# A change to a kernel

A Trainium2 kernel in Tile. Each change is traced through the code before it is run; then its result is given, and at the end why.

## The inputs

From the reference program:

~~~python
kernel_name = 'mk_gnn_ffn_d1_gnn_r8_61dbb5'
~~~

The reference program's inputs, by name, type and shape:

~~~text
x: float32 [1250, 512]
src: int32 [41250]
dst: int32 [41250]
L0_gnn_W1: float32 [128, 512]
L0_gnn_b1: float32 [128]
L0_gnn_W2: float32 [64, 128]
L0_gnn_b2: float32 [64]
L0_gnn_Wd1: float32 [128, 64]
L0_gnn_bd1: float32 [128]
L0_gnn_Wd2: float32 [256, 128]
L0_gnn_bd2: float32 [256]
L0_gnn_Wd3: float32 [512, 256]
L0_gnn_bd3: float32 [512]
L0_ffn_expert_weights: float32 [512, 2]
L0_ffn_expert_indices: int32 [512, 2]
L0_ffn_w1: float32 [8, 512, 256]
L0_ffn_w2: float32 [8, 256, 512]
~~~

## The kernel

This version passes the check below. Parts that the changes do not touch are left out, as marked.

~~~python
from contextlib import ExitStack
import concourse.bass as bass
import concourse.tile as tile
from concourse import mybir
from concourse.masks import make_identity
from concourse._compat import with_exitstack
F32 = mybir.dt.float32
F16 = mybir.dt.float16
BF16 = mybir.dt.bfloat16
U16 = mybir.dt.uint16
I32 = mybir.dt.int32
AF = mybir.ActivationFunctionType
OP = mybir.AluOpType
P = 128
LN_EPS = 1e-5
def kernel_body(tc, *args):
    nc = tc.nc
    with tc.tile_pool(name="flag", bufs=1) as pool:
        flag = pool.tile([1, 1], I32, name="flag")
        sorted_path(tc, flag, *args)
        missed = nc.values_load(flag[0:1, 0:1], min_val=0, max_val=1)
        with tc.If(missed == 1):
            general_path(tc, *args)
GN = 6
SL = 256
WIN = 896
GB = 8
SG = 16
LATE = 2
TW = 16
DBL = 384
# ... lines 32 to 54 left out
):
    nc = tc.nc
    N, D = x.shape
    E = src.shape[0]
    HID = W1T.shape[1]
    LAT = W2T.shape[1]
    D1 = Wd1T.shape[1]
    D2 = Wd2T.shape[1]
    NT = (N + P - 1) // P
    KD = D // P
    K2 = D2 // P
    TOK, TOPK = ew.shape
    TT = TOK // P
    NE, _, FF = w1.shape
    KF = FF // P
    assert HID == P and D1 == P and D == 512 and TOK == 512 and 2 * LAT == P
    NG = (N + GN - 1) // GN
    LASTG = (NG - 1) // SG * SG
    CG = (NG + 1) // 2
    NK = GN * NT
    HT = SL // P
    DS = 21
    NS = CG // DS
    assert HT == 2 and CG <= P and CG % DS == 0 and NT <= TW and GB * NK <= 512
    assert LATE * NT % 4 == 0 and NK % 4 == 0 and DBL % P == 0 and DBL % (SG * GN) == 0
    def rows(t):
        return min(P, N - t * P)
    NF = N // P
    chunks = [(c, min(512, N - c)) for c in range(0, N, 512)]
    WAHEAD = 3
    ctx.enter_context(tc.manual_schedule())
    const = ctx.enter_context(tc.tile_pool(name="const", bufs=1))
    big = ctx.enter_context(tc.tile_pool(name="big", bufs=1))
    wring = ctx.enter_context(tc.tile_pool(name="wring", bufs=WAHEAD))
    work = ctx.enter_context(tc.tile_pool(name="work", bufs=2))
    dram = ctx.enter_context(tc.tile_pool(name="dram", bufs=1, space=bass.MemoryType.DRAM))
    held = ctx.enter_context(tc.tile_pool(name="held", bufs=len(chunks), space=bass.MemoryType.PSUM))
    graph_only = ctx.enter_context(ExitStack())
    graph = graph_only.enter_context(tc.tile_pool(name="graph", bufs=1))
    ohp = graph_only.enter_context(tc.tile_pool(name="ohp", bufs=3))
    accs = graph_only.enter_context(tc.tile_pool(name="accs", bufs=2, space=bass.MemoryType.PSUM))
    mixed = graph_only.enter_context(tc.tile_pool(name="mixed", bufs=3, space=bass.MemoryType.PSUM))
    def held_bank(name):
        return held.tile([P, 512], F32, tag="held", name=name)
    def bank(name):
        return mixed.tile([P, 512], F32, tag="mixed", name=name)
    slope = (GN * E) // N
    half = WIN // 2
    last = E - WIN
    win = graph.tile([CG, 2, WIN], I32)
    rest = []
    for c in range(2):
        starts = [min(max(slope * (c * CG + p) - half, 0), last) for p in range(CG)]
        inner = [p for p in range(CG) if 0 < starts[p] < last]
        lo, hi = inner[0], inner[0] + len(inner) // 16 * 16
        cuts = sorted({0, lo, hi, inner[-1] + 1, CG})
        for a, b in zip(cuts[:-1], cuts[1:]):
            step = starts[a + 1] - starts[a] if b - a > 1 else 0
            assert all(starts[p] == starts[a] + step * (p - a) for p in range(a, b))
            piece = (
                win[a:b, c, :],
                bass.AP(tensor=dst.tensor, offset=dst.offset + starts[a], ap=[[step, b - a], [1, WIN]]),
            )
            if a == lo:
                nc.sync.dma_start(out=piece[0], in_=piece[1])
            else:
                rest.append(piece)
    for to, of in rest:
        nc.scalar.dma_start(out=to, in_=of)
    xs = big.tile([P, NT, D], F32)
    W1s = const.tile([P, KD, HID], F32)
    for t in range(NT):
        nc.sync.dma_start(out=xs[: rows(t), t, :], in_=x[t * P : t * P + rows(t)])
        if t == 0:
            nc.sync.dma_start(out=W1s, in_=W1T.rearrange("(k p) f -> p k f", p=P))
    W2s = const.tile([P, LAT], F32)
    nc.sync.dma_start(out=W2s, in_=W2T)
    Wd1s = const.tile([P, D1], F32)
    for k in range(2):
        nc.sync.dma_start(out=Wd1s[k * LAT : (k + 1) * LAT, :], in_=Wd1T)
    def column(a, n, name):
        t = const.tile([n, 1], F32, name=name)
        nc.sync.dma_start(out=t, in_=a.rearrange("(p o) -> p o", o=1))
        return t
    b1r = const.tile([1, HID], F32)
    nc.sync.dma_start(out=b1r, in_=b1.rearrange("(o f) -> o f", o=1))
    b2s = const.tile([P, 1], F32)
    bd1s = column(bd1, D1, "bd1s")
    bd2s = [column(bd2[k * P : (k + 1) * P], P, f"bd2s{k}") for k in range(K2)]
    gi = const.tile([CG, 2], F32)
    nc.gpsimd.iota(
        gi, pattern=[[CG, 2]], base=0, channel_multiplier=1, allow_small_or_imprecise_dtypes=True
    )
    iota_m = const.tile([P, P], F16)
    nc.gpsimd.iota(
        iota_m, pattern=[[1, P]], base=0, channel_multiplier=0, allow_small_or_imprecise_dtypes=True
    )
    iota_n = const.tile([P, GN, NT], F16)
    nc.gpsimd.iota(
        iota_n,
        pattern=[[TW, GN], [1, NT]],
        base=0,
        channel_multiplier=0,
        allow_small_or_imprecise_dtypes=True,
    )
    iota_n = iota_n.rearrange("p i t -> p (i t)")
    ident = const.tile([P, P], F32)
    make_identity(nc, ident)
    node0 = const.tile([CG, 2], F32)
    nc.vector.tensor_scalar(node0, gi, float(GN), None, op0=OP.mult)
    first = const.tile([CG, 2], F32)
    nc.vector.tensor_scalar(first, gi, float(slope), float(half), op0=OP.mult, op1=OP.subtract)
    nc.vector.tensor_scalar(first, first, 0.0, float(last), op0=OP.max, op1=OP.min)
    lead = const.tile([CG, 2, 2], F32)
    nc.vector.tensor_scalar(lead[:, 0, :], gi, -float(GN), None, op0=OP.mult)
    nc.vector.tensor_scalar(lead[:, 1, :], gi, -float(GN * TW), None, op0=OP.mult)
    ones16 = const.tile([P, 1], F16)
    nc.vector.memset(ones16, 1.0)
    ones = const.tile([P, 1], F32)
    nc.vector.memset(ones, 1.0)
    eps = const.tile([P, 1], F32)
    nc.vector.memset(eps, LN_EPS)
    warm = const.tile([P, 1], F32)
    nc.scalar.activation(warm, eps, AF.Sqrt)
    nc.vector.memset(b2s, 0.0)
    nc.sync.dma_start(out=b2s[:LAT], in_=b2.rearrange("(p o) -> p o", o=1))
    ident16 = const.tile([P, P], F16)
    nc.vector.tensor_copy(ident16, ident)
    identb = const.tile([P, P], BF16)
    nc.vector.tensor_copy(identb, ident)
    mv = const.tile([P, NT, 2], F32)
    dcol = const.tile([P, NT], F32)
    hs = graph.tile([P, NT, HID], F32)
    h2 = graph.tile([P, NT, LAT], F32)
    if NF < NT:
        edge = rows(NF) // 32 * 32
        nc.vector.memset(mv[edge:, NF, :], 1.0)
        nc.vector.memset(dcol[edge:, NF:], 1.0)
        nc.vector.memset(hs[edge:, NF, :], 0.0)
        nc.vector.memset(h2[edge:, NF, :], 0.0)
    lates = [graph.tile([P, SG, NK], F16, name=f"on1_{i}") for i in range(3)]
    for late in lates:
        nc.vector.memset(late, 0.0)
    iota_d = graph.tile([P, 2, HT * CG, GN], F16)
    for c in range(2):
        nc.vector.tensor_copy(
            iota_d[:, c], iota_m[:, :GN].unsqueeze(1).broadcast_to([P, HT * CG, GN])
        )
    nc.vector.memset(iota_d[:, 0, CG:, :LATE], -1.0)
    nc.vector.memset(iota_d[:, 1, CG:LASTG, :LATE], -1.0)
    less = const.tile([CG, 2], F32)
    begin = const.tile([CG, 2], I32)
    sg = graph.tile([CG, 2, SL], I32)
    dg = graph.tile([CG, 2, SL], I32)
    winh = win.bitcast(U16).rearrange("p c (w two) -> p c w two", two=2)
    for c in range(2):
        junk = graph.tile([CG, WIN], F16, tag="junk", name=f"junk{c}")
# ... lines 212 to 228 left out
        for a, to in ((dst, dg), (src, sg)):
# ... lines 230 to 235 left out
    PER = 512 // HID
    products = [held_bank(f"ph{j}") for j in range((NT + PER - 1) // PER)]
    def statistics(t):
        r = rows(t)
        st = work.tile([P, 6], F32, tag="st", name=f"st{t}")
        nc.vector.bn_stats(st[:r], xs[:r, t, :])
        nc.vector.bn_aggr(mv[:r, t, :], st[:r])
    xTs = {}
    def turned(t):
        r = rows(t)
        xc = work.tile([P, D], F32, tag="xc", name=f"xc{t}")
        nc.scalar.activation(xc[:r], xs[:r, t, :], AF.Identity, bias=mv[:r, t, 0:1], scale=-1.0)
        pt = bank(f"pt{t}").rearrange("p (k r) -> p k r", k=KD)
        for k in range(KD):
            nc.tensor.transpose(pt[:, k, :r], xc[:r, k * P : (k + 1) * P], ident[:r, :r])
        xTs[t] = work.tile([P, KD, P], F32, tag="xT", name=f"xT{t}")
        nc.scalar.copy(xTs[t][:, :, :r], pt[:, :, :r])
    def product(t):
        r = rows(t)
        xT = xTs.pop(t)
        to = products[t // PER][:r, (t % PER) * HID : (t % PER + 1) * HID]
        for k in range(KD):
            nc.tensor.matmul(to, xT[:, k, :r], W1s[:, k, :], start=(k == 0), stop=(k == KD - 1))
    keys_m = graph.tile([P, 2 * CG, HT, 4], F16)
    keys_n = graph.tile([P, 2 * CG, HT, 4], F16)
    keys_d = graph.tile([P, 2, HT * CG, 2], F16)
    def keys(c):
        def new(dt, name):
            return graph.tile([CG, SL], dt, tag=name, name=f"{name}{c}")
        key_d = new(F16, "key_d")
        nc.scalar.activation(key_d, dg[:, c, :], AF.Identity, bias=lead[:, 0, c : c + 1])
        scaled = new(F32, "scaled")
        nc.scalar.activation(
            scaled, dg[:, c, :], AF.Identity, bias=lead[:, 1, c : c + 1], scale=float(TW)
        )
        hi7 = new(I32, "hi7")
        nc.vector.tensor_single_scalar(hi7, sg[:, c, :], 7, op=OP.logical_shift_right)
        key_m = new(F16, "key_m")
        nc.vector.scalar_tensor_tensor(
            key_m, hi7, float(-P), sg[:, c, :], op0=OP.mult, op1=OP.add
        )
        key_n = new(F16, "key_n")
        nc.vector.tensor_tensor(key_n, scaled, hi7, op=OP.add)
        return key_m, key_n, key_d
    def turn_keys(c, key_m, key_n, key_d):
        for key, to, name, copy in (
            (key_m, keys_m, "m", nc.scalar.copy),
            (key_n, keys_n, "n", nc.scalar.copy if c else nc.vector.tensor_copy),
            (key_d, keys_d, "d", nc.scalar.copy),
        ):
            pk = bank(f"pk{name}{c}")
            for h in range(HT):
                nc.tensor.matmul(
                    pk[:, h * CG : (h + 1) * CG],
                    key[:, h * P : (h + 1) * P],
                    ident16[:CG, :CG],
                    start=True,
                    stop=True,
                )
            view = pk[:, : HT * CG]
            if name == "d":
                copy(to[:, c], view.unsqueeze(2).broadcast_to([P, HT * CG, 2]))
            else:
                view = view.rearrange("p (h g) -> p g h", h=HT)
                copy(to[:, c * CG : (c + 1) * CG], view.unsqueeze(3).broadcast_to([P, CG, HT, 4]))
    deg = const.tile([DS * GN, 2 * NS], F32)
    dinv = graph.tile([DS * GN, 2 * NS], F32)
    root = graph.tile([DS * GN, 2 * NS], F32)
    lines = dram.tile([2, 2 * CG * GN], F32, name="lines")
    drow = big.tile([P, N], F32)
    rrow = win.rearrange("p c w -> p (c w)").bitcast(F32)[0:1, :N]
    ohd = graph.tile([P, 2, CG * HT, GN], F16)
    def degree_rows(c):
        nc.vector.tensor_tensor(
            ohd[:, c].rearrange("p j (a f) -> p j a f", f=2),
            iota_d[:, c].rearrange("p j (a f) -> p j a f", f=2),
            keys_d[:, c].unsqueeze(2).broadcast_to([P, CG * HT, GN // 2, 2]),
            op=OP.is_equal,
        )
    def degree_sums():
        pd = bank("pd")
        for c in range(2):
            parts = ohd[:, c].rearrange("p (h s g) i -> p s h (g i)", g=DS, h=HT)
            for s in range(NS):
                for h in range(HT):
                    nc.tensor.matmul(
                        pd[: DS * GN, c * NS + s : c * NS + s + 1],
                        parts[:, s, h],
                        ones16,
                        start=(h == 0),
                        stop=(h == HT - 1),
                    )
        nc.scalar.copy(deg, pd[: DS * GN, : 2 * NS])
        nc.scalar.activation(root, deg, AF.Sqrt, bias=ones[: DS * GN])
    def degree_lines():
        nc.vector.reciprocal(dinv, root)
        line = lines[0]
        nc.sync.dma_start(out=line.rearrange("(s q) -> q s", q=DS * GN), in_=dinv)
        nc.sync.dma_start(out=lines[1].rearrange("(s q) -> q s", q=DS * GN), in_=root)
        nc.sync.dma_start(out=dcol[:, :NF], in_=line[: NF * P].rearrange("(t p) -> p t", p=P))
        if NF < NT:
            nc.sync.dma_start(
                out=dcol[: rows(NF), NF : NF + 1], in_=line[NF * P : N].rearrange("(p o) -> p o", o=1)
            )
        nc.sync.dma_start(out=rrow, in_=lines[1:2, :N])
        nc.sync.dma_start(
            out=drow, in_=bass.AP(tensor=line.tensor, offset=line.offset, ap=[[0, P], [1, N]])
        )
    cuts = []
    def cut(h, parts, name):
        r, n = h.shape[0], h.free_size()
        low = work.tile([P, 512], F32, tag="low32", name=f"low{name}")[:r, :n]
        low = low.rearrange("p (a b) -> p a b", b=h.shape[2])
        nc.scalar.copy(parts[0], h)
        def middle():
            nc.vector.tensor_sub(low, h, parts[0])
            nc.scalar.copy(parts[1], low)
        cuts.append(middle)
        cuts.append(lambda: nc.vector.tensor_sub(parts[2], low, parts[1]))
    def cut_on(n):
        for _ in range(min(n, len(cuts))):
            cuts.pop(0)()
    hp = [graph.tile([P, NT, HID], BF16, name=f"hp{i}") for i in range(3)]
    scale = const.tile([P, NT], F32)
    dcol2 = const.tile([P, NT], F32)
    sd = const.tile([P, NT], F32)
    def scales():
        nc.scalar.activation(sd, mv[:, :, 1], AF.Sqrt, bias=eps)
        nc.vector.reciprocal(scale, sd)
        nc.vector.scalar_tensor_tensor(scale, scale, -1.0, dcol, op0=OP.mult, op1=OP.mult)
        nc.vector.tensor_mul(dcol2, dcol, dcol)
    def scaled_parts(j):
        ts = range(j * PER, min(NT, (j + 1) * PER))
        for t in ts:
            r = rows(t)
            nc.scalar.mul(
                hs[:r, t, :],
                products[j][:r, (t - ts[0]) * HID : (t - ts[0] + 1) * HID],
                scale[:r, t : t + 1],
            )
        s = slice(ts[0], ts[-1] + 1)
        cut(hs[:, s, :], [q[:, s, :] for q in hp], f"h{j}")
    T = big.tile([P, NT, NG * GN], BF16)
    supers = [(g, min(SG, NG - g)) for g in range(0, NG, SG)]
    def onehot(to, iota, key):
        n = iota.shape[1]
        j = key.shape[1]
        nc.vector.tensor_tensor(
            to.rearrange("p j (a f) -> p j a f", f=4),
            iota.rearrange("p (a f) -> p a f", f=4).unsqueeze(1).broadcast_to([P, j, n // 4, 4]),
            key.unsqueeze(2).broadcast_to([P, j, n // 4, 4]),
            op=OP.is_equal,
        )
    def source_rows(g0, ng):
        om = ohp.tile([P, SG * HT, P], F16, tag="om", name=f"om{g0}")
        km = keys_m.rearrange("p g h f -> p (g h) f")
        onehot(om[:, : ng * HT], iota_m, km[:, g0 * HT : (g0 + ng) * HT])
        return om
    def target_rows(g0, ng):
        on0 = ohp.tile([P, SG, NK], F16, tag="on0", name=f"on0_{g0}")
        onehot(on0[:, :ng], iota_n, keys_n[:, g0 : g0 + ng, 0, :])
        on1 = lates[g0 // SG % len(lates)]
        n0 = LATE * NT if g0 < LASTG else 0
        onehot(on1[:, :ng, n0:], iota_n[:, n0:], keys_n[:, g0 : g0 + ng, 1, :])
        return on0, on1
    def count(g0, ng, oh, at):
        om, on0, on1 = oh
        acc = accs.tile([P, 512], F32, tag="acc", name=f"acc{g0}")
        for g in range(ng):
            n0 = g * NK
            nc.tensor.matmul(
                acc[:, n0 : n0 + NK], om[:, (at + g) * HT, :], on0[:, at + g, :], start=True, stop=False
            )
            nc.tensor.matmul(
                acc[:, n0 : n0 + NK],
                om[:, (at + g) * HT + 1, :],
                on1[:, at + g, :],
                start=False,
                stop=True,
            )
        nc.scalar.copy(
            T[:, :, g0 * GN : (g0 + ng) * GN],
            acc[:, : ng * NK].rearrange("p (d t) -> p t d", t=NT),
        )
    pieces = []
    def fill(n):
        for _ in range(min(n, len(pieces))):
            pieces.pop(0)()
    h1T = graph.tile([P, N], F32)
    h2hm = big.tile([P, NT, 2 * LAT], BF16)
    h2lo = big.tile([P, NT, LAT], BF16)
    def spread(ps, c, w, t, stationaries, start, stop):
        r = rows(t)
        lo, hi = max(c, t * P), min(c + w, t * P + r)
        whole = [(s, m, T[:r, t, c : c + w], 0, w) for s, m in stationaries]
        loops = []
        if hi > lo:
            loop = identb[:r, lo - t * P : hi - t * P]
            loops = [(s, m, loop, lo - c, hi - c) for s, m in stationaries]
        order = whole + loops if start else loops + whole[::-1]
        for i, (s, m, moving, a, b) in enumerate(order):
            nc.tensor.matmul(
                ps[:m, a:b],
                s[:r, t, :m],
                moving,
                start=start and i == 0,
                stop=stop and i == len(order) - 1,
            )
    def first_layer(c, w, between):
        box = {}
        def part(t):
            if t == 0:
                box["ps"] = bank(f"l1_{c}")
                nc.tensor.matmul(
                    box["ps"][:, :w], b1r, rrow[:, c : c + w], start=True, stop=False
                )
            spread(box["ps"], c, w, t, [(q, HID) for q in hp], False, t == NT - 1)
        def finish():
            nc.scalar.activation(h1T[:, c : c + w], box["ps"][:, :w], AF.Relu)
        def second():
            p2 = bank(f"p2_{c}")
            ts = range(c // P, (c + w + P - 1) // P)
            for t in ts:
                r = rows(t)
                j = (t - ts[0]) * LAT
                nc.tensor.matmul(
                    p2[:r, j : j + LAT], h1T[:, t * P : t * P + r], W2s, start=True, stop=True
                )
                nc.scalar.mul(h2[:r, t, :], p2[:r, j : j + LAT], dcol2[:r, t : t + 1])
            s = slice(ts[0], ts[-1] + 1)
            cut(h2[:, s, :], [h2hm[:, s, :LAT], h2hm[:, s, LAT:], h2lo[:, s, :]], f"g{c}")
        pieces.extend([lambda t=t: part(t) for t in range(NT)])
        pieces.append(finish)
        pieces.extend(between)
        pieces.append(second)
    sums = {}
    def second_parts(c, w, ts):
        def part(t):
            if t == 0:
                sums[c] = held_bank(f"l2_{c}")
            spread(sums[c], c, w, t, [(h2hm, 2 * LAT), (h2lo, LAT)], t == 0, t == NT - 1)
        return [lambda t=t: part(t) for t in ts]
    Wd2s = const.tile([P, D2], F32)
    Wd3s = const.tile([P, K2, D], F32)
    bd3s = const.tile([P, D], F32)
    ews = const.tile([P, TT, TOPK], F32)
    eis = const.tile([P, TT, TOPK], I32)
    expert_w = {}
    def load_expert(e):
        if e < NE:
            a = wring.tile([P, KD, FF], F32, tag="w1", name=f"w1_{e}")
            nc.sync.dma_start(out=a, in_=w1[e].rearrange("(k p) f -> p k f", p=P))
            b = wring.tile([P, KF, D], F32, tag="w2", name=f"w2_{e}")
            nc.sync.dma_start(out=b, in_=w2[e].rearrange("(k p) f -> p k f", p=P))
            expert_w[e] = (a, b)
    for t in range(2):
        statistics(t)
        turned(t)
    made_keys = keys(0)
    statistics(2)
    turn_keys(0, *made_keys)
    for t in range(2):
        product(t)
    made = {0: (source_rows(*supers[0]), *target_rows(*supers[0]))}
    made_keys = keys(1)
    late_keys = made_keys
    nc.sync.dma_start(out=Wd2s, in_=Wd2T)
    nc.sync.dma_start(out=Wd3s, in_=Wd3T.rearrange("(k p) f -> p k f", p=P))
    nc.sync.dma_start(
        out=bd3s, in_=bass.AP(tensor=bd3.tensor, offset=bd3.offset, ap=[[0, P], [1, D]])
    )
    nc.sync.dma_start(out=ews, in_=ew.rearrange("(t p) k -> p t k", p=P))
    nc.sync.dma_start(out=eis, in_=ei.rearrange("(t p) k -> p t k", p=P))
    def weights():
        for e in range(WAHEAD):
            load_expert(e)
    def both(f, *ts):
        return [lambda t=t: f(t) for t in ts]
    plan = {
        (0, 0): both(turned, 2) + [lambda: turn_keys(1, *late_keys)],
        (0, 2): both(statistics, 3),
        (0, 1): both(product, 2),
        (0, 3): both(statistics, 4) + both(degree_rows, 0, 1),
        (1, 0): [degree_sums] + both(turned, 3),
        (1, 2): [degree_lines] + both(statistics, 5),
        (1, 1): both(product, 3) + both(turned, 4),
        (1, 3): both(statistics, 6) + [weights],
        (2, 0): both(product, 4) + both(turned, 5),
        (2, 2): both(statistics, 7),
        (2, 1): both(product, 5) + both(turned, 6),
        (2, 3): both(statistics, 8, 9),
        (3, 0): both(product, 6) + both(turned, 7),
        (3, 2): [scales],
        (3, 1): both(product, 7) + both(turned, 8) + both(scaled_parts, 0),
        (4, 0): both(product, 8) + both(turned, 9) + both(scaled_parts, 1),
        (4, 1): both(product, 9) + both(scaled_parts, 2),
    }
    done = 0
    for k, (g0, ng) in enumerate(supers):
        om, on0, on1 = made.pop(k)
        for at in range(0, SG, GB):
            if k + 1 < len(supers):
                if at == 0:
                    ahead = (source_rows(*supers[k + 1]),)
                else:
                    made[k + 1] = (*ahead, *target_rows(*supers[k + 1]))
            if at < ng:
                count(g0 + at, min(GB, ng - at), (om, on0, on1), at)
            for step in plan.get((k, at // GB), ()):
                step()
            if k > 4:
                fill(3)
            cut_on(2)
            for step in plan.get((k, 2 + at // GB), ()):
                step()
        ready = min(N, (g0 + ng) * GN)
        if ready - done >= DBL and ready < N:
            first_layer(done, ready - done, [])
            done = ready
    begun = done // P
    c0, c1, c2 = chunks
    first_layer(done, N - done, second_parts(*c0, range(begun)))
    pieces.extend(second_parts(*c1, range(begun)))
    while pieces:
        fill(1)
        cut_on(1)
    cut_on(2)
    pieces.extend(second_parts(*c0, range(begun, NT)))
    pieces.extend(second_parts(*c1, range(begun, NT)))
    fill(NT - begun)
    graph_only.close()
    post = ctx.enter_context(tc.tile_pool(name="post", bufs=1))
    psum = ctx.enter_context(tc.tile_pool(name="psum", bufs=5, space=bass.MemoryType.PSUM))
    def bank(name):
        return psum.tile([P, 512], F32, tag="ps", name=name)
    covered = const.tile([DS * GN, 1], F32)
    for t in range(NT):
        r = rows(t)
        nc.vector.tensor_add(xs[:r, t, :], xs[:r, t, :], bd3s[:r])
    z, y1, y2 = {}, {}, {}
    def latent(c, w):
        u = work.tile([P, 512], F32, tag="u", name=f"u2_{c}")
        nc.vector.tensor_mul(u[:, :w], sums[c][:, :w], drow[:, c : c + w])
        z[c] = work.tile([P, 512], F32, tag="z", name=f"z{c}")
        nc.scalar.activation(z[c][:, :w], u[:, :w], AF.Identity, bias=b2s)
    def decode1(c, w):
        p1 = bank(f"pd1_{c}")
        nc.tensor.matmul(p1[:, :w], Wd1s, z[c][:, :w], start=True, stop=True)
        y1[c] = work.tile([P, 512], F32, tag="y1", name=f"y1_{c}")
        nc.scalar.activation(y1[c][:, :w], p1[:, :w], AF.Relu, bias=bd1s)
    def decode2(c, w):
        y2[c] = post.tile([P, K2, 512], F32, tag=f"y2_{c}", name=f"y2_{c}")
        for k in range(K2):
            p2 = bank(f"pd2_{c}_{k}")
            nc.tensor.matmul(
                p2[:, :w], Wd2s[:, k * P : (k + 1) * P], y1[c][:, :w], start=True, stop=True
            )
            nc.scalar.activation(y2[c][:, k, :w], p2[:, :w], AF.Relu, bias=bd2s[k])
    def decode3(c, t):
        r = rows(t)
# ... lines 596 to 607 left out
    x2T = post.tile([P, KD, TOK], F32)
    x2 = post.tile([P, TT, D], F32)
    mv2 = post.tile([P, TT, 2], F32)
    sd2 = post.tile([P, TT], F32)
    rs2 = post.tile([P, TT], F32)
    def second_stats(t):
        st = work.tile([P, 6], F32, tag="st", name=f"st2_{t}")
        nc.vector.bn_stats(st, xs[:, t, :])
        nc.vector.bn_aggr(mv2[:, t, :], st)
    def second_norm():
        nc.scalar.activation(sd2, mv2[:, :, 1], AF.Sqrt, bias=eps)
        nc.vector.reciprocal(rs2, sd2)
        for t in range(TT):
            nc.vector.tensor_scalar(
                x2[:, t, :],
                xs[:, t, :],
                mv2[:, t, 0:1],
                rs2[:, t : t + 1],
                op0=OP.subtract,
                op1=OP.mult,
            )
    def second_turn(t):
        pt = bank(f"qt{t}").rearrange("p (k r) -> p k r", k=KD)
        for k in range(KD):
            nc.tensor.transpose(pt[:, k, :], x2[:, t, k * P : (k + 1) * P], ident)
        nc.scalar.copy(x2T[:, :, t * P : (t + 1) * P], pt)
    eif = const.tile([P, TT * TOPK], F32)
    cw = const.tile([P, NE, TT], F32)
    def router():
        nc.vector.tensor_copy(eif, eis.rearrange("p t k -> p (t k)"))
        for e in range(NE):
            m = work.tile([P, TT, TOPK], F32, tag="cm", name=f"cm{e}")
# ... lines 640 to 648 left out
    def expert(e):
        hT = post.tile([P, KF, TOK], F32, tag=f"hT{e % 2}", name=f"hT{e}")
# ... lines 651 to 690 left out
    second_norm()
    decode1(*c1)
    fill(len(pieces))
    latent(*c2)
    decode2(*c1)
    router()
    decode1(*c2)
    for t in range(TT, 2 * TT):
        decode3(c1[0], t)
    for t in range(TT):
        second_turn(t)
    decode2(*c2)
    for t in range(2 * TT, NT):
        decode3(c2[0], t)
    hT = expert(0)
    for e in range(NE):
        ahead = expert(e + 1) if e + 1 < NE else None
        combine(e, hT)
        load_expert(e + WAHEAD)
        hT = ahead
    pc = bank("pc")
    nc.vector.tensor_reduce(covered, deg, mybir.AxisListType.X, OP.add)
    nc.tensor.matmul(pc[0:1, 0:1], covered, ones[: DS * GN], start=True, stop=True)
    nc.vector.tensor_scalar(flag, pc[0:1, 0:1], float(E), None, op0=OP.not_equal)
@with_exitstack
def general_path(
# ... lines 717 to 721 left out
    W1T: bass.AP,
    b1: bass.AP,
    W2T: bass.AP,
    b2: bass.AP,
    Wd1T: bass.AP,
    bd1: bass.AP,
    Wd2T: bass.AP,
    bd2: bass.AP,
    Wd3T: bass.AP,
    bd3: bass.AP,
# ... lines 732 to 736 left out
):
    nc = tc.nc
    N, D = x.shape
    E = src.shape[0]
    HID = W1T.shape[1]
    LAT = W2T.shape[1]
    D1 = Wd1T.shape[1]
    D2 = Wd2T.shape[1]
    NT = (N + P - 1) // P
    NPAD = NT * P
    KD = D // P
    K2 = D2 // P
    TOK, TOPK = ew.shape
    TT = TOK // P
    NE, _, FF = w1.shape
    KF = FF // P
    assert HID == P and D1 == P and D == 512 and TOK == 512
    def rows(t):
        return min(P, N - t * P)
    chunks = [(c, min(512, N - c)) for c in range(0, N, 512)]
    NB = 3
    WB = (N + NB - 1) // NB
    blocks = [(b * WB, min(WB, N - b * WB)) for b in range(NB)]
    WAHEAD = 3
    const = ctx.enter_context(tc.tile_pool(name="gconst", bufs=1))
    big = ctx.enter_context(tc.tile_pool(name="gbig", bufs=1))
    wring = ctx.enter_context(tc.tile_pool(name="gwring", bufs=WAHEAD))
    ohp = ctx.enter_context(tc.tile_pool(name="gohp", bufs=2))
    work = ctx.enter_context(tc.tile_pool(name="gwork", bufs=2))
    psum = ctx.enter_context(tc.tile_pool(name="gpsum", bufs=8, space=bass.MemoryType.PSUM))
    def bank(name):
        return psum.tile([P, 512], F32, tag="ps", name=name)
    EC = (E + P - 1) // P
# ... lines 770 to 772 left out
    edges_i = const.tile([P, 2, EC], I32)
# ... lines 774 to 786 left out
    iota = const.tile([P, NPAD], F16)
# ... lines 788 to 790 left out
    ident = const.tile([P, P], F32)
    make_identity(nc, ident)
    ones = const.tile([P, P], F32)
    nc.vector.memset(ones, 1.0)
    eps = const.tile([P, 1], F32)
    nc.vector.memset(eps, LN_EPS)
    edges = const.tile([P, 2, EC], F32)
    nc.vector.tensor_copy(edges, edges_i)
    xs = big.tile([P, NT, D], F32)
    NF = N // P
# ... lines 801 to 803 left out
    W1s = const.tile([P, KD, HID], F32)
    nc.scalar.dma_start(out=W1s, in_=W1T.rearrange("(k p) f -> p k f", p=P))
    W2s = const.tile([P, LAT], F32)
    nc.scalar.dma_start(out=W2s, in_=W2T)
    Wd1s = const.tile([LAT, D1], F32)
    nc.scalar.dma_start(out=Wd1s, in_=Wd1T)
    Wd2s = const.tile([P, D2], F32)
    nc.scalar.dma_start(out=Wd2s, in_=Wd2T)
    Wd3s = const.tile([P, K2, D], F32)
    nc.scalar.dma_start(out=Wd3s, in_=Wd3T.rearrange("(k p) f -> p k f", p=P))
    def column(a, n, name):
        t = const.tile([n, 1], F32, name=name)
        nc.scalar.dma_start(out=t, in_=a.rearrange("(p o) -> p o", o=1))
        return t
    b1s = column(b1, HID, "b1s")
    b2s = column(b2, LAT, "b2s")
    bd1s = column(bd1, D1, "bd1s")
    bd2s = [column(bd2[k * P : (k + 1) * P], P, f"bd2s{k}") for k in range(K2)]
    bd3s = const.tile([P, D], F32)
# ... lines 823 to 825 left out
    ews = const.tile([P, TT, TOPK], F32)
    nc.scalar.dma_start(out=ews, in_=ew.rearrange("(t p) k -> p t k", p=P))
    eis = const.tile([P, TT, TOPK], I32)
    nc.scalar.dma_start(out=eis, in_=ei.rearrange("(t p) k -> p t k", p=P))
    expert_w = {}
    def load_expert(e):
        if e < NE:
            a = wring.tile([P, KD, FF], F32, tag="w1", name=f"w1_{e}")
            nc.sync.dma_start(out=a, in_=w1[e].rearrange("(k p) f -> p k f", p=P))
            b = wring.tile([P, KF, D], F32, tag="w2", name=f"w2_{e}")
            nc.sync.dma_start(out=b, in_=w2[e].rearrange("(k p) f -> p k f", p=P))
            expert_w[e] = (a, b)
    for e in range(WAHEAD):
        load_expert(e)
    def normalised(t, r, name):
        st = work.tile([P, 6], F32, tag="st", name=f"{name}st{t}")
        nc.vector.bn_stats(st[:r], xs[:r, t, :])
        mv = work.tile([P, 2], F32, tag="mv", name=f"{name}mv{t}")
        nc.vector.bn_aggr(mv[:r], st[:r])
        sd = work.tile([P, 1], F32, tag="sd", name=f"{name}sd{t}")
        nc.scalar.activation(sd[:r], mv[:r, 1:2], AF.Sqrt, bias=eps[:r])
        rs = work.tile([P, 1], F32, tag="rs", name=f"{name}rs{t}")
        nc.vector.reciprocal(rs[:r], sd[:r])
        xn = work.tile([P, D], F32, tag="xn", name=f"{name}xn{t}")
# ... lines 850 to 853 left out
    def transposed(xn, r, to, name):
        pt = bank(name).rearrange("p (k r) -> p k r", k=KD)
        for k in range(KD):
            nc.tensor.transpose(pt[:, k, :r], xn[:r, k * P : (k + 1) * P], ident[:r, :r])
        nc.scalar.copy(to, pt[:, :, :r])
    hs = big.tile([P, NT, HID], F32)
    def first_product(t):
        r = rows(t)
        xn = normalised(t, r, "a")
        xT = work.tile([P, KD, P], F32, tag="xT", name=f"xT{t}")
        transposed(xn, r, xT[:, :, :r], f"pt{t}")
        ph = bank(f"ph{t}")
        for k in range(KD):
            nc.tensor.matmul(
                ph[:r, :HID], xT[:, k, :r], W1s[:, k, :], start=(k == 0), stop=(k == KD - 1)
            )
        nc.scalar.copy(hs[:r, t, :], ph[:r, :HID])
        nc.gpsimd.tensor_add(xs[:r, t, :], xs[:r, t, :], bd3s[:r])
    for t in range(NT):
        first_product(t)
    T = big.tile([P, NT, N], F32)
    nc.vector.memset(T, 0.0)
    with tc.For_i(0, EC, 1) as j:
        ohs = ohp.tile([P, NPAD], F16, name="ohs")
        nc.vector.tensor_scalar(ohs, iota, edges[:, 0, bass.ds(j, 1)], None, op0=OP.is_equal)
        ohd = ohp.tile([P, NPAD], F16, name="ohd")
# ... lines 880 to 887 left out
    degp = big.tile([P, NPAD], F32)
# ... lines 889 to 897 left out
    def inverse_root(to, ps, name):
        n = to.shape[1]
        sq = work.tile([P, 512], F32, tag="sq", name=name)
        nc.scalar.activation(sq[:, :n], ps[:, :n], AF.Sqrt)
        nc.vector.reciprocal(to, sq[:, :n])
    dcol = const.tile([P, NT], F32)
    pd = bank("pdcol")
# ... lines 905 to 909 left out
    drow = big.tile([P, N], F32)
    for c, w in chunks:
        pr = bank(f"pdrow{c}")
        nc.tensor.matmul(pr[:, :w], ones, degp[:, c : c + w], start=True, stop=True)
        inverse_root(drow[:, c : c + w], pr, f"sqr{c}")
    def spread(h, m, c, w, name):
        ps = bank(name)
        for t in range(NT):
            r = rows(t)
            nc.tensor.matmul(
                ps[:m, :w], h[:r, t, :m], T[:r, t, c : c + w], start=(t == 0), stop=(t == NT - 1)
            )
        u = work.tile([P, 512], F32, tag="u", name=f"u{name}")
        nc.vector.tensor_mul(u[:m, :w], ps[:m, :w], drow[:m, c : c + w])
        return u
# ... lines 925 to 927 left out
    h1T = big.tile([P, N], F32)
    h2 = big.tile([P, NT, LAT], F32)
# ... lines 930 to 941 left out
    eif = const.tile([P, TT * TOPK], F32)
    nc.vector.tensor_copy(eif, eis.rearrange("p t k -> p (t k)"))
    cw = const.tile([P, NE, TT], F32)
    for e in range(NE):
        m = work.tile([P, TT, TOPK], F32, tag="cm", name=f"cm{e}")
# ... lines 947 to 955 left out
    def decode(c, w):
        u = spread(h2, LAT, c, w, f"l2_{c}")
        zT = work.tile([LAT, 512], F32, tag="zT", name=f"zT{c}")
# ... lines 959 to 961 left out
        y1 = work.tile([P, 512], F32, tag="y1", name=f"y1_{c}")
        nc.scalar.activation(y1[:, :w], p1[:, :w], AF.Relu, bias=bd1s)
        y2 = work.tile([P, K2, 512], F32, tag="y2", name=f"y2_{c}")
# ... lines 965 to 984 left out
    x2T = big.tile([P, KD, TOK], F32)
    def second_norm():
        for t in range(TT):
            xn = normalised(t, P, "b")
            transposed(xn, P, x2T[:, :, t * P : (t + 1) * P], f"qt{t}")
    def expert(e):
        hT = work.tile([P, KF, TOK], F32, tag="hT", name=f"hT{e}")
# ... lines 992 to 1029 left out
_TRANSPOSED = {"L0_gnn_W1", "L0_gnn_W2", "L0_gnn_Wd1", "L0_gnn_Wd2", "L0_gnn_Wd3"}
_INS = [
# ... lines 1032 to 1036 left out
def kernel(**inputs):
# ... lines 1038 to 1044 left out
    for name in _INS:
# ... lines 1046 to 1048 left out
        args.append(
            nc.dram_tensor(f"in_{name}_dram", a.shape, _mybir.dt.from_np(a.dtype), kind="ExternalInput").ap()
        )
    shape = _np.shape(inputs["x"])
    args.append(nc.dram_tensor("out_dram", shape, _mybir.dt.float32, kind="ExternalOutput").ap())
# ... lines 1054 to 1058 left out
~~~

## The check

Each version is built for the chip and then run in the instruction-level simulator with its race detector on. The run must end, and the outputs must be finite and agree with the reference within bounds. A version can fail by a data race, a semaphore race, a deadlock, NaN or inf, wrong values, a read of memory that it has not written, or a refusal by the build. The simulator fills memory that was never written with NaN and refuses most reads of bytes that still belong to an earlier tile. Tile gives a tile its slot at its first write; tiles of one tag take their slots in the order in which the code first writes them, while other ready work may be reordered; a deadlock over slots is found when the kernel is built. The race detector takes semaphore waits and drains, with what follows from them, as order. Queue order serves between TensorE's matmuls and transposes, except in the row-tile case below; on another engine it does not order a compute instruction's write after an earlier compute instruction's read, whatever the distance. It also counts as data races, when nothing orders them, two engines on one PSUM bank and 32-partition quadrant, reads included; two matmuls from different row tiles of one tiling mode into one bank and quadrant; and two Pool instructions in which different Q7 cores both read or both write the same 16 partitions, the cores being counted from each operand's start partition. A wait on an engine's compute instruction covers its earlier compute instructions. Most reads of SBUF or PSUM bytes last written under another tensor's name are refused, padding included.

## Change 1, to the kernel above

~~~diff
--- before.py
+++ after.py
@@ -73,9 +73,7 @@
     CG = (NG + 1) // 2
     NK = GN * NT
     HT = SL // P
-    DS = 21
-    NS = CG // DS
-    assert HT == 2 and CG <= P and CG % DS == 0 and NT <= TW and GB * NK <= 512
+    assert HT == 2 and CG <= P and NT <= TW and GB * NK <= 512
     assert LATE * NT % 4 == 0 and NK % 4 == 0 and DBL % P == 0 and DBL % (SG * GN) == 0
     def rows(t):
         return min(P, N - t * P)
@@ -123,24 +121,13 @@
         nc.scalar.dma_start(out=to, in_=of)
     xs = big.tile([P, NT, D], F32)
     W1s = const.tile([P, KD, HID], F32)
-    for t in range(NT):
-        nc.sync.dma_start(out=xs[: rows(t), t, :], in_=x[t * P : t * P + rows(t)])
+    SOON = 5
+    def load_x(t, q):
+        q.dma_start(out=xs[: rows(t), t, :], in_=x[t * P : t * P + rows(t)])
+    for t in range(SOON):
+        load_x(t, nc.sync)
         if t == 0:
             nc.sync.dma_start(out=W1s, in_=W1T.rearrange("(k p) f -> p k f", p=P))
-    W2s = const.tile([P, LAT], F32)
-    nc.sync.dma_start(out=W2s, in_=W2T)
-    Wd1s = const.tile([P, D1], F32)
-    for k in range(2):
-        nc.sync.dma_start(out=Wd1s[k * LAT : (k + 1) * LAT, :], in_=Wd1T)
-    def column(a, n, name):
-        t = const.tile([n, 1], F32, name=name)
-        nc.sync.dma_start(out=t, in_=a.rearrange("(p o) -> p o", o=1))
-        return t
-    b1r = const.tile([1, HID], F32)
-    nc.sync.dma_start(out=b1r, in_=b1.rearrange("(o f) -> o f", o=1))
-    b2s = const.tile([P, 1], F32)
-    bd1s = column(bd1, D1, "bd1s")
-    bd2s = [column(bd2[k * P : (k + 1) * P], P, f"bd2s{k}") for k in range(K2)]
     gi = const.tile([CG, 2], F32)
     nc.gpsimd.iota(
         gi, pattern=[[CG, 2]], base=0, channel_multiplier=1, allow_small_or_imprecise_dtypes=True
@@ -176,13 +163,13 @@
     nc.vector.memset(eps, LN_EPS)
     warm = const.tile([P, 1], F32)
     nc.scalar.activation(warm, eps, AF.Sqrt)
-    nc.vector.memset(b2s, 0.0)
-    nc.sync.dma_start(out=b2s[:LAT], in_=b2.rearrange("(p o) -> p o", o=1))
     ident16 = const.tile([P, P], F16)
     nc.vector.tensor_copy(ident16, ident)
     identb = const.tile([P, P], BF16)
     nc.vector.tensor_copy(identb, ident)
     mv = const.tile([P, NT, 2], F32)
+    deg = const.tile([P, NT], F32)
+    root = const.tile([P, NT], F32)
     dcol = const.tile([P, NT], F32)
     hs = graph.tile([P, NT, HID], F32)
     h2 = graph.tile([P, NT, LAT], F32)
@@ -190,6 +177,8 @@
         edge = rows(NF) // 32 * 32
         nc.vector.memset(mv[edge:, NF, :], 1.0)
         nc.vector.memset(dcol[edge:, NF:], 1.0)
+        nc.vector.memset(root[edge:, NF:], 1.0)
+        nc.vector.memset(deg[edge:, NF:], 0.0)
         nc.vector.memset(hs[edge:, NF, :], 0.0)
         nc.vector.memset(h2[edge:, NF, :], 0.0)
     lates = [graph.tile([P, SG, NK], F16, name=f"on1_{i}") for i in range(3)]
@@ -268,6 +257,9 @@
         nc.scalar.activation(
             scaled, dg[:, c, :], AF.Identity, bias=lead[:, 1, c : c + 1], scale=float(TW)
         )
+        if c == 0:
+            for t in range(SOON, NT):
+                load_x(t, nc.scalar)
         hi7 = new(I32, "hi7")
         nc.vector.tensor_single_scalar(hi7, sg[:, c, :], 7, op=OP.logical_shift_right)
         key_m = new(F16, "key_m")
@@ -298,50 +290,53 @@
             else:
                 view = view.rearrange("p (h g) -> p g h", h=HT)
                 copy(to[:, c * CG : (c + 1) * CG], view.unsqueeze(3).broadcast_to([P, CG, HT, 4]))
-    deg = const.tile([DS * GN, 2 * NS], F32)
-    dinv = graph.tile([DS * GN, 2 * NS], F32)
-    root = graph.tile([DS * GN, 2 * NS], F32)
-    lines = dram.tile([2, 2 * CG * GN], F32, name="lines")
+    line = dram.tile([NT * P], F32, name="line")
     drow = big.tile([P, N], F32)
     rrow = win.rearrange("p c w -> p (c w)").bitcast(F32)[0:1, :N]
-    ohd = graph.tile([P, 2, CG * HT, GN], F16)
+    ohd = graph.tile([P, HT, 2 * CG, GN], F16)
     def degree_rows(c):
         nc.vector.tensor_tensor(
-            ohd[:, c].rearrange("p j (a f) -> p j a f", f=2),
-            iota_d[:, c].rearrange("p j (a f) -> p j a f", f=2),
-            keys_d[:, c].unsqueeze(2).broadcast_to([P, CG * HT, GN // 2, 2]),
+            ohd[:, :, c * CG : (c + 1) * CG].rearrange("p h g (a f) -> p h g a f", f=2),
+            iota_d[:, c].rearrange("p (h g) (a f) -> p h g a f", h=HT, f=2),
+            keys_d[:, c]
+            .rearrange("p (h g) f -> p h g f", h=HT)
+            .unsqueeze(3)
+            .broadcast_to([P, HT, CG, GN // 2, 2]),
             op=OP.is_equal,
         )
+    nodes = ohd.rearrange("p h g i -> p h (g i)")
     def degree_sums():
         pd = bank("pd")
-        for c in range(2):
-            parts = ohd[:, c].rearrange("p (h s g) i -> p s h (g i)", g=DS, h=HT)
-            for s in range(NS):
-                for h in range(HT):
-                    nc.tensor.matmul(
-                        pd[: DS * GN, c * NS + s : c * NS + s + 1],
-                        parts[:, s, h],
-                        ones16,
-                        start=(h == 0),
-                        stop=(h == HT - 1),
-                    )
-        nc.scalar.copy(deg, pd[: DS * GN, : 2 * NS])
-        nc.scalar.activation(root, deg, AF.Sqrt, bias=ones[: DS * GN])
-    def degree_lines():
-        nc.vector.reciprocal(dinv, root)
-        line = lines[0]
-        nc.sync.dma_start(out=line.rearrange("(s q) -> q s", q=DS * GN), in_=dinv)
-        nc.sync.dma_start(out=lines[1].rearrange("(s q) -> q s", q=DS * GN), in_=root)
-        nc.sync.dma_start(out=dcol[:, :NF], in_=line[: NF * P].rearrange("(t p) -> p t", p=P))
-        if NF < NT:
-            nc.sync.dma_start(
-                out=dcol[: rows(NF), NF : NF + 1], in_=line[NF * P : N].rearrange("(p o) -> p o", o=1)
-            )
-        nc.sync.dma_start(out=rrow, in_=lines[1:2, :N])
+        for t in range(NT):
+            r = rows(t)
+            for h in range(HT):
+                nc.tensor.matmul(
+                    pd[:r, t : t + 1],
+                    nodes[:, h, t * P : t * P + r],
+                    ones16,
+                    start=(h == 0),
+                    stop=(h == HT - 1),
+                )
+        for r, ts in ((P, slice(0, NF)), (rows(NT - 1), slice(NF, NT))):
+            nc.scalar.activation(root[:r, ts], pd[:r, ts], AF.Sqrt, bias=ones[:r])
+            nc.scalar.copy(deg[:r, ts], pd[:r, ts])
+    def degree_row():
+        for c, w in chunks:
+            pr = bank(f"pr{c}")
+            for h in range(HT):
+                nc.tensor.matmul(
+                    pr[0:1, :w], ones16, nodes[:, h, c : c + w], start=(h == 0), stop=(h == HT - 1)
+                )
+            nc.scalar.activation(rrow[:, c : c + w], pr[0:1, :w], AF.Sqrt, bias=ones[0:1])
+    def degree_inverse():
+        nc.vector.reciprocal(dcol, root)
+        nc.vector.tensor_mul(dcol2, dcol, dcol)
+        nc.sync.dma_start(out=line.rearrange("(t p) -> p t", p=P), in_=dcol)
         nc.sync.dma_start(
             out=drow, in_=bass.AP(tensor=line.tensor, offset=line.offset, ap=[[0, P], [1, N]])
         )
     cuts = []
+    slot = [0]
     def cut(h, parts, name):
         r, n = h.shape[0], h.free_size()
         low = work.tile([P, 512], F32, tag="low32", name=f"low{name}")[:r, :n]
@@ -350,20 +345,23 @@
         def middle():
             nc.vector.tensor_sub(low, h, parts[0])
             nc.scalar.copy(parts[1], low)
-        cuts.append(middle)
-        cuts.append(lambda: nc.vector.tensor_sub(parts[2], low, parts[1]))
-    def cut_on(n):
-        for _ in range(min(n, len(cuts))):
-            cuts.pop(0)()
+        cuts.append((slot[0], middle))
+        cuts.append((slot[0] + 1, lambda: nc.vector.tensor_sub(parts[2], low, parts[1])))
+    def cut_on():
+        if cuts and cuts[0][0] < slot[0]:
+            cuts.pop(0)[1]()
+        slot[0] += 1
     hp = [graph.tile([P, NT, HID], BF16, name=f"hp{i}") for i in range(3)]
     scale = const.tile([P, NT], F32)
     dcol2 = const.tile([P, NT], F32)
     sd = const.tile([P, NT], F32)
-    def scales():
-        nc.scalar.activation(sd, mv[:, :, 1], AF.Sqrt, bias=eps)
-        nc.vector.reciprocal(scale, sd)
-        nc.vector.scalar_tensor_tensor(scale, scale, -1.0, dcol, op0=OP.mult, op1=OP.mult)
-        nc.vector.tensor_mul(dcol2, dcol, dcol)
+    def deviations(a, b):
+        nc.scalar.activation(sd[:, a:b], mv[:, a:b, 1], AF.Sqrt, bias=eps)
+    def scales(a, b):
+        nc.vector.reciprocal(scale[:, a:b], sd[:, a:b])
+        nc.vector.scalar_tensor_tensor(
+            scale[:, a:b], scale[:, a:b], -1.0, dcol[:, a:b], op0=OP.mult, op1=OP.mult
+        )
     def scaled_parts(j):
         ts = range(j * PER, min(NT, (j + 1) * PER))
         for t in ts:
@@ -441,7 +439,7 @@
                 start=start and i == 0,
                 stop=stop and i == len(order) - 1,
             )
-    def first_layer(c, w, between):
+    def first_layer(c, w):
         box = {}
         def part(t):
             if t == 0:
@@ -461,12 +459,14 @@
                 nc.tensor.matmul(
                     p2[:r, j : j + LAT], h1T[:, t * P : t * P + r], W2s, start=True, stop=True
                 )
+            for t in ts:
+                r = rows(t)
+                j = (t - ts[0]) * LAT
                 nc.scalar.mul(h2[:r, t, :], p2[:r, j : j + LAT], dcol2[:r, t : t + 1])
             s = slice(ts[0], ts[-1] + 1)
             cut(h2[:, s, :], [h2hm[:, s, :LAT], h2hm[:, s, LAT:], h2lo[:, s, :]], f"g{c}")
         pieces.extend([lambda t=t: part(t) for t in range(NT)])
         pieces.append(finish)
-        pieces.extend(between)
         pieces.append(second)
     sums = {}
     def second_parts(c, w, ts):
@@ -488,17 +488,38 @@
             b = wring.tile([P, KF, D], F32, tag="w2", name=f"w2_{e}")
             nc.sync.dma_start(out=b, in_=w2[e].rearrange("(k p) f -> p k f", p=P))
             expert_w[e] = (a, b)
-    for t in range(2):
-        statistics(t)
-        turned(t)
-    made_keys = keys(0)
+    statistics(0)
+    turned(0)
+    statistics(1)
+    turned(1)
+    product(0)
     statistics(2)
-    turn_keys(0, *made_keys)
-    for t in range(2):
-        product(t)
+    turned(2)
+    product(1)
+    first_keys = keys(0)
+    statistics(3)
+    turn_keys(0, *first_keys)
+    turned(3)
+    product(2)
     made = {0: (source_rows(*supers[0]), *target_rows(*supers[0]))}
-    made_keys = keys(1)
-    late_keys = made_keys
+    statistics(4)
+    late_keys = keys(1)
+    W2s = const.tile([P, LAT], F32)
+    nc.sync.dma_start(out=W2s, in_=W2T)
+    Wd1s = const.tile([P, D1], F32)
+    for k in range(2):
+        nc.sync.dma_start(out=Wd1s[k * LAT : (k + 1) * LAT, :], in_=Wd1T)
+    def column(a, n, name):
+        t = const.tile([n, 1], F32, name=name)
+        nc.sync.dma_start(out=t, in_=a.rearrange("(p o) -> p o", o=1))
+        return t
+    b1r = const.tile([1, HID], F32)
+    nc.sync.dma_start(out=b1r, in_=b1.rearrange("(o f) -> o f", o=1))
+    b2s = const.tile([P, 1], F32)
+    nc.vector.memset(b2s, 0.0)
+    nc.sync.dma_start(out=b2s[:LAT], in_=b2.rearrange("(p o) -> p o", o=1))
+    bd1s = column(bd1, D1, "bd1s")
+    bd2s = [column(bd2[k * P : (k + 1) * P], P, f"bd2s{k}") for k in range(K2)]
     nc.sync.dma_start(out=Wd2s, in_=Wd2T)
     nc.sync.dma_start(out=Wd3s, in_=Wd3T.rearrange("(k p) f -> p k f", p=P))
     nc.sync.dma_start(
@@ -511,24 +532,22 @@
             load_expert(e)
     def both(f, *ts):
         return [lambda t=t: f(t) for t in ts]
+    SPLIT = PER * (NT // PER)
     plan = {
-        (0, 0): both(turned, 2) + [lambda: turn_keys(1, *late_keys)],
-        (0, 2): both(statistics, 3),
-        (0, 1): both(product, 2),
-        (0, 3): both(statistics, 4) + both(degree_rows, 0, 1),
-        (1, 0): [degree_sums] + both(turned, 3),
-        (1, 2): [degree_lines] + both(statistics, 5),
-        (1, 1): both(product, 3) + both(turned, 4),
-        (1, 3): both(statistics, 6) + [weights],
-        (2, 0): both(product, 4) + both(turned, 5),
-        (2, 2): both(statistics, 7),
-        (2, 1): both(product, 5) + both(turned, 6),
-        (2, 3): both(statistics, 8, 9),
-        (3, 0): both(product, 6) + both(turned, 7),
-        (3, 2): [scales],
-        (3, 1): both(product, 7) + both(turned, 8) + both(scaled_parts, 0),
-        (4, 0): both(product, 8) + both(turned, 9) + both(scaled_parts, 1),
-        (4, 1): both(product, 9) + both(scaled_parts, 2),
+        (0, 0): both(product, 3) + [lambda: turn_keys(1, *late_keys)],
+        (0, 2): both(statistics, 5),
+        (0, 1): both(turned, 4, 5),
+        (0, 3): both(statistics, 6) + both(degree_rows, 0, 1),
+        (1, 0): both(product, 4) + [degree_sums] + both(turned, 6),
+        (1, 2): [degree_inverse] + both(statistics, 7),
+        (1, 1): both(product, 5) + both(turned, 7) + [lambda: deviations(0, SPLIT)],
+        (1, 3): both(statistics, 8) + [lambda: scales(0, SPLIT), weights],
+        (2, 0): both(product, 6) + both(turned, 8) + both(scaled_parts, 0),
+        (2, 2): both(statistics, 9),
+        (2, 1): both(product, 7) + both(turned, 9) + [lambda: deviations(SPLIT, NT)],
+        (2, 3): [lambda: scales(SPLIT, NT)],
+        (3, 0): both(product, 8) + both(scaled_parts, 1),
+        (3, 1): both(product, 9) + both(scaled_parts, 2) + [degree_row],
     }
     done = 0
     for k, (g0, ng) in enumerate(supers):
@@ -543,23 +562,28 @@
                 count(g0 + at, min(GB, ng - at), (om, on0, on1), at)
             for step in plan.get((k, at // GB), ()):
                 step()
-            if k > 4:
-                fill(3)
-            cut_on(2)
+            if k > 3:
+                fill(3 if k < 8 else 4)
+            cut_on()
             for step in plan.get((k, 2 + at // GB), ()):
                 step()
         ready = min(N, (g0 + ng) * GN)
         if ready - done >= DBL and ready < N:
-            first_layer(done, ready - done, [])
+            first_layer(done, ready - done)
             done = ready
+    c0, c1, c2 = chunks
     begun = done // P
-    c0, c1, c2 = chunks
-    first_layer(done, N - done, second_parts(*c0, range(begun)))
+    fill(len(pieces))
+    first_layer(done, N - done)
+    last = pieces.pop()
+    pieces.extend(second_parts(*c0, range(begun)))
+    pieces.insert(len(pieces) - begun // 2, last)
     pieces.extend(second_parts(*c1, range(begun)))
     while pieces:
         fill(1)
-        cut_on(1)
-    cut_on(2)
+        cut_on()
+    while cuts:
+        cut_on()
     pieces.extend(second_parts(*c0, range(begun, NT)))
     pieces.extend(second_parts(*c1, range(begun, NT)))
     fill(NT - begun)
@@ -568,7 +592,7 @@
     psum = ctx.enter_context(tc.tile_pool(name="psum", bufs=5, space=bass.MemoryType.PSUM))
     def bank(name):
         return psum.tile([P, 512], F32, tag="ps", name=name)
-    covered = const.tile([DS * GN, 1], F32)
+    covered = const.tile([P, 1], F32)
     for t in range(NT):
         r = rows(t)
         nc.vector.tensor_add(xs[:r, t, :], xs[:r, t, :], bd3s[:r])
@@ -710,7 +734,7 @@
         hT = ahead
     pc = bank("pc")
     nc.vector.tensor_reduce(covered, deg, mybir.AxisListType.X, OP.add)
-    nc.tensor.matmul(pc[0:1, 0:1], covered, ones[: DS * GN], start=True, stop=True)
+    nc.tensor.matmul(pc[0:1, 0:1], covered, ones, start=True, stop=True)
     nc.vector.tensor_scalar(flag, pc[0:1, 0:1], float(E), None, op0=OP.not_equal)
 @with_exitstack
 def general_path(
~~~

### Trace

1. The diff, hunk by hunk.
   - `DS`, `NS` and one assert go.
   - `xs` loads: tiles 0-4 on sync; tiles 5 and up on scalar inside `keys(0)`. Small constants load later.
   - `deg`, `root` become `[P, NT]` const tiles with edge memsets.
   - `lines` becomes 1-D `line`; `ohd` becomes `[P, HT, 2*CG, GN]`. `degree_sums`, `degree_row` and `degree_inverse` replace `degree_sums` and `degree_lines`.
   - `cut` tags entries with a slot number; `cut_on()` takes no count and pops at most one.
   - `scales` is split by columns, with `deviations`.
   - `first_layer` loses `between`; in `second` the multiplies follow all matmuls.
   - Prologue and `plan` are reordered; `fill` starts at `k > 3`, with 3 or 4 pieces; the tail is reordered.
   - `covered` grows to `[P, 1]`.

2. Sizes. `plan` names tiles up to 9, so NT = 10. The old asserts (CG divisible by 21, CG <= 128) with NT = 10 give CG = 105, NG 209 or 210, N from 1249 to 1260. NF = 9, the last tile has 97 to 108 rows, `edge` = 96. NK = 60, PER = 4, SPLIT = 8, 14 supers of two half-trips each.

3. Are `deg` and `root` written everywhere they are read? Columns 0-8 come from `root[:P, 0:9]`; column 9 from rows :r plus the memset of rows 96-127. `reciprocal(dcol, root)` reads 128 x 10, all written. `deg` is covered the same way, with zeros in the padding rows, so the sum over `covered` with all 128 `ones` counts only real rows. Closed.

4. `nodes` holds 2*105*6 = 1260 columns per `h`. The last slice is `1152 : N`, at most 1260, so it is in bounds. `degree_rows` writes `c*105:(c+1)*105` for both c at (0,3), before `degree_sums` at (1,0). Each `pd` column finishes its two-matmul group before the next starts; the Trainium skill's PSUM page says `first_mm` clears bits and not data, so finished columns survive.

5. `rrow` lies in `win`, 1792 words, enough for N. It is now written by ScalarE in `degree_row` at (3,1), chunks of at most 512 columns, one bank each. The first `part(0)` comes at k = 4, after that in trace order, and the same tile name carries the dependency. `line` takes 1280 elements from `dcol` before `drow` reads N of them. Nothing printed shows whether a 1-D DRAM tile is refused, so it carries no verdict.

6. Prologue order. `statistics(t)` precedes `turned(t)` for each t: 5 is at (0,2) then (0,1), where the second key means half 1 and so runs later; 7 at (1,2) then (1,1); 9 at (2,2) then (2,1). `xT` has two slots: before `turned(2)`, `product(0)` has run; at (0,1) `turned(4)` and `turned(5)` follow `product(2)` and `product(3)`; `product(4)` precedes `turned(6)`. No cycle appears. `xs` tile 5 is loaded in `keys(0)`, before `statistics(5)`.

7. Scales. `deviations(0, 8)` at (1,1) follows `statistics(7)`; `dcol` is made at (1,2). `scaled_parts(0)` at (2,0) needs products 0-3, `scaled_parts(1)` at (3,0) products 4-7, `scaled_parts(2)` at (3,1) products 8 and 9, issued just before. All are there.

8. Question: are all three `hp` parts written before `part(t)` reads them? `cut` writes `parts[0]` at once, but `hp[1]` and `hp[2]` through the queue. `slot[0]` equals 2k + half when `cut_on()` is reached. By hand:
   - slot 4, (2,0): `scaled_parts(0)` queues (4, mid0), (5, sub0). 4 < 4 is false; nothing pops.
   - slot 5, (2,1): mid0.
   - slot 6, (3,0): queues (6, mid1), (7, sub1); pops sub0.
   - slot 7, (3,1): queues (7, mid2), (8, sub2); pops mid1.
   - slot 8, (4,0): `cut_on()` pops sub1.
   - slot 9, (4,1): pops mid2.
   - slot 10, (5,0): pops sub2.

9. The reads beside it. At the end of k = 3, `ready` = 64*6 = 384 and `done` = 0, so `first_layer(0, 384)` puts ten parts, `finish` and `second` in `pieces`. `if k > 3: fill(3 if k < 8 else 4)` stands before `cut_on()`:
   - (4,0): parts 0, 1, 2, tiles of group 0, complete since slot 6.
   - (4,1): parts 3, 4, 5; tiles 4 and 5 are group 1, whose sub1 ran at slot 8. Good.
   - (5,0): parts 6, 7, 8; tile 8 is group 2. mid2 ran at slot 9, so `hp[1]` is there, but sub2, which writes `hp[2][:, 8:10, :]`, is popped only after this `fill(3)`.
   `part(8)` calls `spread(..., [(q, HID) for q in hp], False, ...)`, and `whole` takes every stationary, so a matmul uses `hp[2][:128, 8, :128]`.

10. Could something else order or fill those bytes? `hp` has no memset; only `scaled_parts` writes it, through `cut`. The tile has its slot from sub0 and sub1, but the tile-8 range of `hp[2]` is untouched. Dependencies follow traced order, so sub2 becomes a later write that waits on the read; reordering cannot put it in front. The removed version used `cut_on(2)` per half-trip and started filling one super later, and that is the margin lost. It is therefore no race: the accesses are ordered, the wrong way round.

11. Part 9 is at (5,1), after sub2, so the gap is tile 8 alone. Remaining places: the final `while pieces` loop interleaves one `cut_on()` per piece; the `last` reuse comes after its integer uses; `b2s` is memset before its DMA. The first two are met only after the fault at k = 5.

12. Weighing. The fault at (5,0) is certain on every schedule: the stationary for tile 8's low part is read with 128 x 128 elements never written. It would also spread NaN into `l1_0`, but the unwritten read is met first. The 1-D `line` is only an unknown. The forecast is a failure by reading unwritten memory.

Verdict before the run: it reads memory that it has not written, or goes out of bounds (chance of passing: 4 in 100).

### Result

The version read memory that it had not written, or went out of bounds.

~~~text
RuntimeError: Attempt to read data for sbuf tensor hp2_192 (id: 46) accessed memory that's uninitialized
~~~

## Trying a fix

Steps 8 to 10 already found this: `hp2_192` is `hp[2]`, whose columns for tile 8 `part(8)` reads at slot 10 before sub2. `cut_on` must also clear entries that queued up behind another group's; draining every due entry keeps the one-slot spacing.

~~~diff
--- before.py
+++ after.py
@@ -349,5 +349,5 @@
         cuts.append((slot[0] + 1, lambda: nc.vector.tensor_sub(parts[2], low, parts[1])))
     def cut_on():
-        if cuts and cuts[0][0] < slot[0]:
+        while cuts and cuts[0][0] < slot[0]:
             cuts.pop(0)[1]()
         slot[0] += 1
~~~

Slot 8 now pops sub1 and mid2, and slot 9 pops sub2, before the fill at (5,0) reads tile 8. Sub1 still precedes mid2, so the two `low32` slots keep their order. Later cuts of `h2` never overlap in the queue, and tiles 6 to 8 are finished before `second_parts` reads them. The final loop still ends because `slot` grows. Lines left out and a hidden fault in the reordered parts remain the risk. Chance of passing: 88 in 100.

The patched version passed the check.

The run confirms that draining every due entry puts sub2 before `part(8)`, and that no second fault shows; the patched version was not run on a chip. It cures the fault by order of issue alone. It gives up the limit of one entry per half-trip: by the count, sub1 and mid2 share slot 8. Moving `cut_on()` ahead of `fill` would also serve by the count.

## Why change 1 failed

The deciding rule is this: Tile takes dependencies in traced order, so a write issued after its reader cannot supply it, whatever the schedule. Before the change `cut_on(2)` and filling only from k = 5 kept the deferred writes ahead. A chip would be harmed: the matmul would take leftover SBUF bytes as the low part of tile 8 (not run).

The trace in hindsight. Steps 8 and 9 decided it, by setting the slot count beside three pieces per half-trip from k = 4. Recounted, their numbers hold. Step 10's account of the old margin also holds: `cut_on(2)` emptied group 2's cuts at (4,1), and filling began at k = 5. The 1-D `line`, left open in step 5, is settled by the build and by the patched version, which keeps it. The verdict rested on no left-out line; step 9 reads `spread` and its matmul from printed lines.

To carry over. Where deferred writes are drained from a queue at a fixed rate while another queue issues their readers, tabulate both by half-trip, including which call stands first, whenever a change lowers the drain rate, queues the writes later or starts the readers earlier.
